# A change to a kernel

A Trainium2 kernel in raw Bass. Each change is traced through the code before it is run; then its result is given, and at the end why.

## The inputs

From the reference program:

~~~python
kernel_name = 'mk_seq_postln_d2_jaxref_r4_7ae0bc'
~~~

The reference program's inputs, by name, type and shape:

~~~text
L0_attn_x: float32 [2, 1024, 512]
L0_attn_cos: float32 [1024, 32]
L0_attn_sin: float32 [1024, 32]
L0_attn_Wq: float32 [512, 512]
L0_attn_Wk: float32 [512, 512]
L0_attn_Wv: float32 [512, 512]
L0_attn_Wo: float32 [512, 512]
L0_ffn_gate_up_packed: int32 [2816, 64]
L0_ffn_gate_up_scales: float16 [4, 2816]
L0_ffn_down_packed: int32 [512, 176]
L0_ffn_down_scales: float16 [11, 512]
L1_attn_Wq: float32 [32, 512]
L1_attn_Wk: float32 [32, 512]
L1_attn_Wog: float32 [512, 512]
L1_attn_Wig: float32 [512, 512]
L1_attn_Wo: float32 [512, 512]
L1_attn_g_norm_w: float32 [512]
L1_ffn_router_weight: float32 [512]
L1_ffn_router_bias: float32 [1]
L1_ffn_w1: float32 [512, 2048]
L1_ffn_b1: float32 [2048]
L1_ffn_w2: float32 [2048, 512]
L1_ffn_b2: float32 [512]
~~~

## The kernel

This version passes the check below. Parts that the changes do not touch are left out, as marked.

~~~python
from contextlib import ExitStack
import concourse.bass as bass
from concourse import mybir
F32 = mybir.dt.float32
F32R = mybir.dt.float32r
F16 = mybir.dt.float16
I32 = mybir.dt.int32
U16 = mybir.dt.uint16
ALU = mybir.AluOpType
ACT = mybir.ActivationFunctionType
AX = mybir.AxisListType
ds = bass.ds
P = 128
NB = 2
T = 1024
C = 512
KC = C // P
BLK = 512
TB = BLK // P
NBLK = NB * T // BLK
# ... lines 21 to 27 left out
        self.engine, self.sem, self.per_turn = engine, sem, per_turn
# ... lines 29 to 40 left out
def layer_norm_block(dve, n, r, st, mv, var, rstd, filler, s_r, s_st, s_ag, s_var, s_rstd, s_out):
# ... lines 42 to 49 left out
    dve.tensor_scalar(var[:, :], mv[:, :, 1], LN_EPS, None, ALU.add).then_inc(s_var, 1)
# ... lines 51 to 70 left out
        self.before = sb("before", [P, P])
# ... lines 72 to 106 left out
def linear_attention(nc, x, xT, wT, woT, x1, const):
    ctx, sems = ExitStack(), []
    ctx.callback(clear_semaphores, nc, sems)
    with ctx:
# ... lines 111 to 142 left out
        ps = ctx.enter_context(nc.psum_tensor("ps_attn", [P, 8, 512], F32))
# ... lines 144 to 211 left out
        def _(act):
            for c in range(KC):
                act.wait_ge(s_x0[c], START + 16)
                act.activation(xt_hi[0][:, c, :], xt_raw[0][:, c, :], ACT.Copy).then_inc(s_x0h, 1)
                act.wait_ge(s_kv_w[0][c], START + 16)
                act.activation(w_hi[0][:, c, :], w_raw[0][:, c, :], ACT.Copy).then_inc(s_kv_wh[0], 1)
            for c in range(KC):
                act.wait_ge(s_kv_w[1][c], START + 16)
                act.activation(w_hi[1][:, c, :], w_raw[1][:, c, :], ACT.Copy).then_inc(s_kv_wh[1], 1)
            with act.Fori(0, NB) as b:
                for h in range(2):
                    for t in range(TB):
# ... lines 224 to 229 left out
                        act.activation(v1[n % 2][:, :, 0:P], ps[:, PROJ + 2 * (n % 2) + 1, :].rearrange("p (g e) -> p g e", g=KC),
                                       ACT.Copy).then_inc(s_v, 1)
                        if t == 1:
# ... lines 233 to 237 left out
                            act.activation(xt_hi[1 - h][:, :, :], xt_raw[1 - h][:, :, :], ACT.Copy).then_inc(s_xth, 1)
# ... lines 239 to 242 left out
                for t in range(NT):
                    act.wait_ge(s_tp, START + NT * b + t + 1)
                    act.wait_ge(s_y, START + NT * b + max(0, t - 1))
                    act.activation(at_hi[t % 2][:, :, :], ps[:, TP + t % 2, :].rearrange("p (k n) -> p k n", k=KC),
                                   ACT.Copy).then_inc(s_ath, 1)
        @block.vector
        def _(dve):
# ... lines 250 to 267 left out
            with dve.Fori(0, NB) as b:
                steps.turn(b)
                for h in range(2):
                    for t in range(TB):
# ... lines 272 to 275 left out
                        dve.scalar_tensor_tensor(out=k[n % 2][:, :], in0=ps[:, PROJ + 2 * (n % 2), :], scalar=0.0,
                                                 in1=e_k[:, :], op0=ALU.max, op1=ALU.add).then_inc(s_k, 1)
                    for m in range(KC):
                        dve.wait_ge(s_eq, START + 8 * b + 4 * h + m + 1)
                        steps.done(dve.tensor_scalar(e_q[:, :], e_q[:, :], 1.0, None, ALU.min))
                        dve.scalar_tensor_tensor(out=q[h][:, m, :], in0=ps[:, QP + m % 2, :], scalar=0.0,
                                                 in1=e_q[:, :], op0=ALU.max, op1=ALU.add).then_inc(s_qr, 1)
# ... lines 283 to 292 left out
                for t in range(NT + 2):
                    if t < NT:
# ... lines 295 to 297 left out
                        for a in range(2):
                            ins = dve.tensor_scalar(z[:, 8 * a:8 * a + 8].rearrange("p (g h) -> p g h", g=2), num[:, a, :, P:P + HG], 1e-6, None, ALU.add)
# ... lines 300 to 314 left out
                    if 2 <= t:
# ... lines 316 to 319 left out
                        dve.tensor_tensor(r[u % 3][:, :], ps[:, YP + u % 2, :], x_res[u % 4][:, :], ALU.add).then_inc(s_r, 1)
# ... lines 321 to 324 left out
                        dve.tensor_scalar(var[u % 2][:, :], mv[u % 3][:, 1:2], LN_EPS, None, ALU.add).then_inc(s_var, 1)
# ... lines 326 to 442 left out
class FinishRows:
# ... lines 444 to 483 left out
    def take(self, act, b, y):
        act.wait_ge(self.s_r, START + TB * b)
        for t in range(TB):
            act.activation(self.y[:, t, :], y[:, t, :], ACT.Copy).then_inc(self.s_ye, 1)
# ... lines 488 to 492 left out
    def mean_square(self, dve, b):
        dve.wait_ge(self.s_ss, START + TB * b + TB)
        dve.tensor_scalar(self.ms[:, :], self.ss[:, :], 1.0 / C, RMS_EPS, ALU.mult, ALU.add).then_inc(self.s_ms, 1)
# ... lines 496 to 498 left out
    def add_residual(self, dve, b, t):
# ... lines 500 to 502 left out
        dve.scalar_tensor_tensor(out=self.r[:, t, :], in0=self.y[:, t, :], scalar=self.rms[:, t:t + 1],
                                 in1=self.x_res[:, t, :], op0=ALU.mult, op1=ALU.add).then_inc(self.s_r, 1)
# ... lines 505 to 507 left out
    def variance(self, dve, b):
# ... lines 509 to 513 left out
        dve.tensor_scalar(self.var[:, :], self.mv[:, :, 1], LN_EPS, None, ALU.add).then_inc(self.s_var, 1)
# ... lines 515 to 522 left out
def fp4_feed_forward(nc, x1, gu_packed, gu_scales, dn_packed, dn_scales, rows, const):
    ctx, sems = ExitStack(), []
    ctx.callback(clear_semaphores, nc, sems)
    with ctx:
# ... lines 527 to 554 left out
        ps = ctx.enter_context(nc.psum_tensor("ps_fp4", [P, 8, 512], F32))
        Y, G = 0, 4
# ... lines 557 to 593 left out
        def _(sp):
# ... lines 595 to 616 left out
            with sp.Fori(1, NBLK) as b:
                load(b, (b + 1) % NBLK)
                rows.store(sp, b - 1)
                rows.load_residual(sp, b)
            sp.wait_ge(rows.s_sto, START + 16 * (NBLK - 1))
            sp.wait_ge(s_x, START + 16 * (NBLK + 1))
        @block.scalar
        def _(act):
            act.wait_ge(s_gs, START + 16)
            act.activation(gu_scale[:, :, :], gu_scale16[:, :, :], ACT.Copy).then_inc(s_gsc, 1)
            act.wait_ge(s_gsc, START + 1)
            def x_high(n):
                for c in range(KC):
                    act.wait_ge(s_tp, START + KC * n + c + 1)
                    act.activation(xt_hi[:, c, :], ps[:, G + c, :], ACT.Copy).then_inc(s_xth, 1)
            def values(j, part):
                n = chunks.index((j, part))
                act.wait_ge(s_n2, START + n + 1)
                act.activation(gu_val[:, part * IT + j, :, :].rearrange("p k o -> p (k o)"),
                               nib[n % SLOTS][:, :].bitcast(F16)[:, 1:2 * C:2], ACT.Copy, scale=FP16_UNBIAS).then_inc(s_v, 1)
            def down_values(j):
# ... lines 638 to 642 left out
                act.activation(dn_val[j % 2][:, :], nib[n % SLOTS][:, :].bitcast(F16)[:, 1:2 * C:2], ACT.Copy,
                               scale=FP16_UNBIAS).then_inc(s_dv, 1)
            def first_group(b, j, part):
# ... lines 646 to 651 left out
                act.activation(acc[part][j % 2][:, :], ps[:, G, :], ACT.Copy,
# ... lines 653 to 657 left out
            def h_high(b, j):
                act.wait_ge(s_h, START + IT * b + j + 1)
                act.wait_ge(s_dn, START + IT * b + max(0, j - HS + 1))
                act.activation(h_hi[j % HS][:, :], h[j % 2][:, :], ACT.Copy).then_inc(s_hh, 1)
# ... lines 662 to 689 left out
            with act.Fori(1, NBLK) as b:
                run(b, False)
            take(NBLK - 1)
        @block.vector
        def _(dve):
# ... lines 695 to 697 left out
            dve.tensor_scalar(shift[:, :], lane[:, :], -1.0, 28.0, ALU.mult, ALU.add).then_inc(s_sh, 1)
# ... lines 699 to 725 left out
            def groups(b, j, part):
                u = 2 * (IT * b + j) + part
                a = acc[part][j % 2]
                for c in range(1, KC):
# ... lines 730 to 734 left out
                    dve.scalar_tensor_tensor(out=a[:, :], in0=ps[:, G + c, :], scalar=gu_scale[:, part * IT + j, c:c + 1],
                                             in1=a[:, :], op0=ALU.mult, op1=ALU.add).then_inc(s_acc, 1)
# ... lines 737 to 762 left out
            with dve.Fori(1, NBLK) as b:
                run(b, False)
        @block.gpsimd
        def _(pool):
# ... lines 767 to 789 left out
            with pool.Fori(1, NBLK) as b:
# ... lines 791 to 798 left out
        def _(pe):
# ... lines 800 to 853 left out
            with pe.Fori(1, NBLK) as b:
# ... lines 855 to 871 left out
def gated_attention_and_routing(nc, x2, wqkT, wogT, wigT, woT, norm_w, router_w, router_b, x3, score, rows,
# ... lines 873 to 876 left out
    with ctx:
# ... lines 878 to 886 left out
        K = 1024
# ... lines 888 to 895 left out
        AT_O_F, AT_O = arena.take(8 * K), arena.take(16 * K)
# ... lines 897 to 905 left out
        o_f = put("o_f", [P, KC, BLK], AT_O_F)
        o_hi = put("o_hi", [P, KC, BLK], AT_O, F32R)
        o_lo = put("o_lo", [P, KC, BLK], AT_O + 8 * K, F32R)
# ... lines 909 to 982 left out
        ps = ctx.enter_context(nc.psum_tensor("ps_gla", [P, 8, 512], F32))
        G, Y, F, A, O, S, OT = 0, 2, 3, 4, 5, 6, 7
# ... lines 985 to 993 left out
        s_x = [sem(f"gx_loaded{n}") for n in range(NBLK)]
# ... lines 995 to 1026 left out
        s_oh = sem("o_hi_done")
        s_ol = sem("o_lo_done")
        s_of = sem("o_joined")
        s_go = sem("go_done")
        s_sg = sem("gsilu_done")
        s_p = sem("p_ready")
# ... lines 1033 to 1094 left out
        LAST = NBLK - 1
# ... lines 1096 to 1113 left out
        def _(sp):
# ... lines 1115 to 1130 left out
            def chunk(n):
# ... lines 1132 to 1135 left out
                elif n == 2:
                    sp.wait_ge(s_qk, NBLK)
# ... lines 1138 to 1146 left out
            sp.wait_ge(rows.s_sto, START + 16 * NBLK)
# ... lines 1148 to 1160 left out
            sp.wait_ge(s_y, TB * NBLK)
# ... lines 1162 to 1165 left out
            sp.wait_ge(s_sto, 16 * TB * NBLK)
# ... lines 1167 to 1174 left out
                    sp.dma_start(m_raw[k % SLOTS][:, :, :], x3[2 * k:2 * k + 2, :, :].rearrange("t p c -> p t c")).then_inc(s_px[k % SLOTS], 16)
                if k >= 1:
                    sp.wait_ge(s_pout, 2 * k)
                    sp.dma_start(out[2 * k - 2:2 * k, :, :].rearrange("t p c -> p t c"), m_raw[(k - 1) % SLOTS][:, :, :]).then_inc(s_all[(k - 1) % SLOTS], 16)
            plain_stored(sp, NPL)
        @block.scalar
        def _(act):
            def weight_high(i):
                act.wait_ge(s_w[i], 32 if i == WQK else 16)
                act.activation(w_hi[i][:, :, :], w_raw[i][:, :, :], ACT.Copy).then_inc(s_wh, 1)
            def x_high(n, c):
                act.wait_ge(s_tp, KC * n + c + 1)
                act.activation(xt_hi[n % 2][:, c, :], ps[:, x_bank(n, c), :], ACT.Copy).then_inc(s_xth, 1)
            def take_qk(n):
                act.wait_ge(s_qk, n + 1)
                act.activation(qk_f[:, :], ps[:, F, :], ACT.Copy).then_inc(s_qkf, 1)
            def exponentials(n):
                tok = ps[:, A, :].rearrange("p (t f) -> p t f", t=TB)
                act.wait_ge(s_qx, n + 1)
                act.activation(kx[:, :, :], tok[:, :, DK:2 * DK], ACT.Exp, scale=-1.0).then_inc(s_ke, 1)
                act.activation(qx[:, :, :], qx[:, :, :], ACT.Exp).then_inc(s_qe, 1)
                act.wait_ge(s_ks, n + 1)
                act.activation(kx[:, :, :], ks[:, :, :], ACT.Exp).then_inc(s_k2, 1)
                act.wait_ge(s_k2, n + 1)
                act.activation(soft[:, :, :, :], kx[:, :, :].unsqueeze(2).to_broadcast([P, TB, REP, DK]), ACT.Ln, bias=1.0).then_inc(s_sp, 1)
            def decays(n):
                act.wait_ge(s_sum, n + 1)
                act.wait_ge(s_s, TB * n)
                act.activation(decay[:, :, :, :].rearrange("p a t d -> p (a t d)"), ps[:, F, :], ACT.Exp, scale=-1.0)
                act.activation(grow[:, :, :].rearrange("p t d -> p (t d)"), ps[:, F, 0:P], ACT.Exp)
                act.activation(dec[:, :], ps[:, A, D_COL:D_COL + TB], ACT.Exp, scale=-1.0).then_inc(s_dec, 1)
            def take_features(n, t):
                i = TB * n + t
                act.wait_ge(s_ftt, i + 1)
                act.wait_ge(s_pl, KC * n)
                if i >= 2:
                    act.wait_ge(s_o, i - 1)
                act.activation(pair_t[t % 2][:, :, :].rearrange("d a n -> d (a n)"), ps[0:2 * DK, F, 0:2 * P], ACT.Copy).then_inc(s_pt, 1)
                act.activation(q_parts[t % 2][:, :], ps[:, F, 2 * P:3 * P], ACT.Copy).then_inc(s_qh, 1)
            def state_high(n, t):
                i = TB * n + t
                act.wait_ge(s_s, i + 1)
                if i:
                    act.wait_ge(s_o, i)
                act.activation(s_parts[t % 2][:, :], state[t % 2][:, :], ACT.Copy).then_inc(s_sh, 1)
            def take_o(n, t):
                i = TB * n + t
                act.wait_ge(s_o, i + 1)
                act.wait_ge(s_ott, i)
                act.wait_ge(s_ss, i)
                act.activation(o_tok[:, :], ps[:, O, :], ACT.Copy).then_inc(s_ot, 1)
            def square_o(n, t):
                i = TB * n + t
                act.wait_ge(s_ot, i + 1)
                act.wait_ge(s_pl, KC * n)
                if n >= 2:
                    act.wait_ge(s_rms, n - 1)
                act.activation(junk_a[:, :], o_tok[:, :], ACT.Square, accum_out=ss[n % 2][:, t:t + 1]).then_inc(s_ss, 1)
            def o_high(n, t):
# ... lines 1234 to 1241 stand in the diff
                if m == 0:
                    act.wait_ge(s_pl, KC * n)
                    act.wait_ge(s_ss, TB * n + TB)
                elif m == 2:
                    act.wait_ge(s_o, TB * n + TB)
                elif m == 3:
                    act.wait_ge(s_ott, TB * n + TB)
                    act.wait_ge(s_ss, TB * n + TB)
                act.activation(sg[m][:, :], ps[:, G + m % 2, :], ACT.Silu).then_inc(s_sg, 1)
            def p_high(n, m):
                act.wait_ge(s_p, KC * n + m + 1)
                if n == 0 and m == 0:
                    act.wait_ge(rows.s_r, START + TB * NBLK)
                act.wait_ge(s_y, TB * n)
                act.activation(p_hi[:, m, :], sg[m][:, :], ACT.Copy).then_inc(s_ph, 1)
            def upper_half(n):
                act.wait_ge(m_w[n % SLOTS], 16 * (n // SLOTS + 1))
                if n < 2:
                    act.wait_ge(s_go, KC * LAST)
                elif n < 8:
                    act.wait_ge(s_go, KC * NBLK)
                elif n == 12:
                    act.wait_ge(s_p, KC * NBLK)
                elif n == 13:
                    act.wait_ge(s_sto, 16 * TB * NBLK)
                    act.wait_ge(s_dot, TB * NBLK)
                elif n == 15:
                    act.wait_ge(s_cnt, NB * (3 * NT8 - 1))
                else:
                    act.wait_ge(s_y, TB * NBLK)
                act.activation(m_hi[n][:, :, :], raw(n), ACT.Copy).then_inc(m_wh, 1)
            def pair_weights(b):
                act.wait_ge(s_sc, 2 * b + 2)
                tiles = slice(NT8 * b, NT8 * (b + 1))
                act.activation(pair[:, tiles, 1], routed[:, tiles], ACT.Sigmoid).then_inc(s_sig, 1)
            def take_scores(b, bank):
                act.wait_ge(s_bc, b + 1)
                act.activation(scores[b][:, :].rearrange("p (a n) -> p a n", a=2), ps[:, bank:bank + 2, :], ACT.Copy).then_inc(s_sb, 1)
            def selected_high(b):
                for c in range(KC):
                    act.wait_ge(m_tp, KC * b + c + 1)
                    act.activation(mxt_hi[:, c, :], ps[:, H + c, :], ACT.Copy).then_inc(m_xth, 1)
            rows.squares(act, LAST)
            weight_high(WQK)
            for c in range(KC):
                x_high(0, c)
            weight_high(WIG)
            take_qk(0)
            exponentials(0)
            weight_high(WOG)
            decays(0)
            for n in range(NBLK):
                for t in range(TB):
                    take_features(n, t)
                    if n < LAST:
                        x_high(n + 1, t)
                    elif t in (1, 2):
# ... lines 1299 to 1328 left out
            for b in range(NB):
                if b:
                    selected_high(b)
                for j in range(FT + 1):
                    if j < FT:
# ... lines 1334 to 1340 left out
                        act.activation(h_hi[j % HS][:, :], h[j % 2][:, :], ACT.Copy).then_inc(m_hh, 1)
# ... lines 1342 to 1348 left out
        def _(dve):
# ... lines 1350 to 1355 left out
            def softmax_and_sigmoid(n):
                dve.wait_ge(s_tok, n + 1)
                tok = ps[:, A, :].rearrange("p (t f) -> p t f", t=TB)
                dve.tensor_reduce(q_max[:, :], tok[:, :, 0:DK], AX.X, ALU.max).then_inc(s_qm, 1)
                dve.wait_ge(s_qm, n + 1)
                dve.tensor_tensor(qx[:, :, :], tok[:, :, 0:DK], q_max[:, :].unsqueeze(2).to_broadcast([P, TB, DK]),
                                  ALU.subtract).then_inc(s_qx, 1)
                dve.wait_ge(s_ke, n + 1)
                dve.tensor_scalar(kx[:, :, :], kx[:, :, :], 1.0, None, ALU.add).then_inc(s_k1, 1)
                dve.wait_ge(s_k1, n + 1)
                dve.reciprocal(ks[:, :, :], kx[:, :, :]).then_inc(s_ks, 1)
                dve.wait_ge(s_qe, n + 1)
                dve.tensor_reduce(q_sum[:, :], qx[:, :, :], AX.X, ALU.add).then_inc(s_qn, 1)
                dve.wait_ge(s_qn, 3 * n + 1)
                dve.reciprocal(q_inv[:, :], q_sum[:, :]).then_inc(s_qn, 1)
                dve.wait_ge(s_qn, 3 * n + 2)
                dve.tensor_tensor(qs[:, :, :], qx[:, :, :], q_inv[:, :].unsqueeze(2).to_broadcast([P, TB, DK]), ALU.mult).then_inc(s_qn, 1)
            def features(n):
                def copies(v):
                    return v.unsqueeze(2).to_broadcast([P, TB, REP, DK])
                dve.wait_ge(s_dec, n + 1)
                dve.wait_ge(s_qn, 3 * n + 3)
                dve.wait_ge(s_su, TB * n)
                dve.tensor_tensor(k_pair[:, :, 0, :], ks[:, :, :], grow[:, :, :], ALU.mult)
                dve.tensor_tensor(k_pair[:, :, 1, :], ks[:, :, :], decay[:, 1, :, :], ALU.mult)
                for a in range(2):
                    half = slice(a * HALF, (a + 1) * HALF)
                    dve.tensor_tensor(q_pair[half, :, a, :], qs[half, :, :], decay[half, 0, :, :], ALU.mult)
                dve.tensor_tensor(q_state[:, :, :, :], copies(qs[:, :, :]), copies(decay[:, 2, :, :]), ALU.mult)
                dve.tensor_tensor(k_end[:, :, :, :], copies(ks[:, :, :]), copies(decay[:, 3, :, :]), ALU.mult).then_inc(s_ft, 1)
            def q_low(n, t):
                i = TB * n + t
                dve.wait_ge(s_qh, i + 1)
                q = q_parts[t % 2]
                for a in (1, 3):
                    part = slice(a * DK, (a + 1) * DK)
                    ins = dve.tensor_tensor(q[part, :], ps[part, F, 2 * P:3 * P], q[part, :].bitcast(F32), ALU.subtract)
                ins.then_inc(s_ql, 1)
            def mask(n, t):
                i = TB * n + t
                dve.wait_ge(s_a, i + 1)
                if i >= 2:
                    dve.wait_ge(s_o, i - 1)
                dve.tensor_tensor(at[t % 2][:, :], ps[:, A, 0:P], const.upto[:, :], ALU.mult).then_inc(s_at, 1)
            def next_state(n, t):
                i = TB * n + t
                dve.wait_ge(s_su, i + 1)
                if i >= 2:
                    dve.wait_ge(s_sl, i - 1)
                if n % 2 == 0 and t == 0:
                    dve.tensor_copy(state[t % 2][:, :], ps[:, S, :]).then_inc(s_s, 1)
                else:
                    dve.wait_ge(s_s, i)
                    dve.scalar_tensor_tensor(out=state[t % 2][:, :], in0=state[1 - t % 2][:, :], scalar=dec[:, t:t + 1],
                                             in1=ps[:, S, :], op0=ALU.mult, op1=ALU.add).then_inc(s_s, 1)
            def state_low(n, t):
                i = TB * n + t
                dve.wait_ge(s_sh, i + 1)
                low = slice(P // 2, P)
                dve.tensor_tensor(s_parts[t % 2][low, :], state[t % 2][low, :], s_parts[t % 2][low, :].bitcast(F32),
                                  ALU.subtract).then_inc(s_sl, 1)
            def o_low(n, t):
                i = TB * n + t
                dve.wait_ge(s_oh, i + 1)
                dve.tensor_tensor(o_lo[:, :, t * P:(t + 1) * P], ps[:, OT, :].rearrange("p (m n) -> p m n", m=KC),
                                  o_hi[:, :, t * P:(t + 1) * P].bitcast(F32), ALU.subtract).then_inc(s_ol, 1)
            def mean_square(n):
                dve.wait_ge(s_ss, TB * n + TB)
                dve.wait_ge(s_rms, n)
                dve.tensor_scalar(ms[:, :], ss[n % 2][:, :], 1.0 / C, GLA_EPS, ALU.mult, ALU.add).then_inc(s_ms, 1)
            def gated(n, m):
                k = KC * n + m
                dve.wait_ge(s_sg, k + 1)
                dve.wait_ge(s_of, TB * n + TB)
                dve.tensor_tensor(sg[m][:, :], sg[m][:, :], o_f[:, m, :], ALU.mult).then_inc(s_p, 1)
            def residual(n, t):
                i = TB * n + t
                if t == 0:
                    dve.wait_ge(s_rms, n + 1)
                dve.wait_ge(s_y, i + 1)
                x = xs[n % XS]
                dve.scalar_tensor_tensor(out=x[:, t, :], in0=ps[:, y_bank(n, t), :], scalar=rms[n % 2][:, t:t + 1], in1=x[:, t, :],
                                         op0=ALU.mult, op1=ALU.add).then_inc(s_r, 1)
                dve.wait_ge(s_r, i + 1)
                dve.memset(filler[:, :], 0.0)
                dve.bn_stats(st[:, t, :], x[:, t, :]).then_inc(s_st, 1)
            def variance(n):
                dve.wait_ge(s_st, TB * n + TB)
                dve.memset(filler[:, :], 0.0)
                for t in range(TB):
                    dve.bn_aggr(mv[:, t, :], st[:, t, :]).then_inc(s_ag, 1)
                dve.wait_ge(s_ag, TB * n + TB)
                dve.tensor_scalar(var[:, :], mv[:, :, 1], LN_EPS, None, ALU.add).then_inc(s_var, 1)
            def normalise(n):
                dve.wait_ge(s_rstd, n + 1)
                x = xs[n % XS]
                for t in range(TB):
                    dve.tensor_scalar(x[:, t, :], x[:, t, :], mv[:, t, 0:1], rstd[:, t:t + 1], ALU.subtract,
                                      ALU.mult).then_inc(s_out, 1)
            def router(n):
                dve.wait_ge(s_out, TB * n + TB)
                dve.wait_ge(s_sc, n)
                if n == 0:
                    dve.wait_ge(s_rw, 32)
                    dve.wait_ge(s_wl, 1)
                for t in range(TB):
                    dve.wait_ge(s_dot, TB * n + t)
                    dve.tensor_tensor_reduce(out=router_junk[:, :], in0=xs[n % XS][:, t, :], in1=rw_sb[:, :], scale=1.0, scalar=0.0,
                                             op0=ALU.mult, op1=ALU.add, accum_out=dot[:, t:t + 1]).then_inc(s_dot, 1)
                dve.wait_ge(s_dot, TB * n + TB)
                dve.tensor_scalar(score[:, TB + TB * n:TB + TB * (n + 1)], dot[:, :], rb_sb[:, 0:1], None, ALU.add).then_inc(s_sc, 1)
            def lower_half(n):
                dve.wait_ge(m_wh, n + 1)
                dve.tensor_tensor(m_lo[n][:, :, :], raw(n), m_hi[n][:, :, :].bitcast(F32), ALU.subtract).then_inc(m_wl, 1)
            def diagonals(b):
                tiles = slice(NT8 * b, NT8 * (b + 1))
                dve.wait_ge(s_sc, 2 * b + 2)
                if b == 0:
                    dve.wait_ge(rows.s_sto, START + 16 * NBLK)
                else:
                    dve.wait_ge(s_sto, 16 * TB * LAST)
                    dve.wait_ge(s_dot, TB * LAST)
                dve.tensor_tensor(diag[b][:, :, :], const.ident[:, :].unsqueeze(1).to_broadcast([P, NT8, P]),
                                  routed[:, tiles].unsqueeze(2).to_broadcast([P, NT8, P]), ALU.mult).then_inc(s_diag, 1)
            def rank(b, t):
                k = (3 * NT8 - 1) * b + max(0, 3 * t - 1)
# ... lines 1482 to 1489 left out
                for a, (lo, hi, op) in enumerate(todo):
                    dve.tensor_scalar(junk[:, lo:hi], scores[b][:, lo:hi], s_t, None, op, ALU.add,
# ... lines 1492 to 1499 left out
                dve.scalar_tensor_tensor(out=row[b][:, t:t + 1], in0=counts[:, 0, t:t + 1], scalar=counts[:, 1, t:t + 1],
                                         in1=counts[:, 2, t:t + 1], op0=ALU.add, op1=ALU.add).then_inc(s_row, 1)
# ... lines 1502 to 1505 left out
            def plain_statistics(k):
# ... lines 1507 to 1516 left out
                dve.tensor_scalar(p_var[k % 2][:, :], p_mv[k % 2][:, :, 1], LN_EPS / 4, None, ALU.add).then_inc(s_pvar, 1)
# ... lines 1518 to 1523 left out
            def selected_residual(b):
# ... lines 1525 to 1527 left out
                for t in range(TB):
                    dve.wait_ge(m_b2, 2 * TB * b + t + 1)
                    dve.scalar_tensor_tensor(out=xsel[b][:, t, :], in0=b2_sb[:, :], scalar=sel[b][:, t, 1:2], in1=xsel[b][:, t, :],
                                             op0=ALU.mult, op1=ALU.add).then_inc(m_b2, 1)
            def add_outputs(b):
                for t in range(TB):
                    dve.wait_ge(m_yt, TB * b + t + 1)
                    dve.wait_ge(m_b2, 2 * TB * b + TB + t + 1)
                    dve.scalar_tensor_tensor(out=xsel[b][:, t, :], in0=ps[:, MY + t, :], scalar=sel[b][:, t, 1:2], in1=xsel[b][:, t, :],
                                             op0=ALU.mult, op1=ALU.add).then_inc(m_r, 1)
# ... lines 1538 to 1551 left out
            for n in range(NBLK):
# ... lines 1553 to 1570 left out
                mean_square(n)
                if n < LAST:
                    softmax_and_sigmoid(n + 1)
                if 0 < n < LAST:
                    normalise(n - 1)
                if n == 2:
                    router(1)
                    diagonals(0)
                gated(n, 0)
                gated(n, 1)
                if n < LAST:
                    features(n + 1)
                else:
                    rank(0, 7)
                if n == 2:
                    rank(0, 0)
                elif n == 1:
                    router(0)
                gated(n, 2)
                if n == 2:
                    rank(0, 1)
                gated(n, 3)
                if n == 2:
                    rank(0, 2)
            variance(2)
            lower_half(0)
            lower_half(1)
            normalise(2)
            router(2)
            residual(LAST, 0)
            residual(LAST, 1)
            selected_low(0)
            residual(LAST, 2)
            lower_half(2)
            residual(LAST, 3)
            variance(LAST)
            normalise(LAST)
            router(LAST)
            diagonals(1)
            for n in range(3, 6):
                lower_half(n)
            for t in range(NT8):
                rank(1, t)
                lower_half(6 + t)
            for n in range(6 + NT8, NCH):
                lower_half(n)
            dve.wait_ge(m_b2l, 16)
            for b in range(NB):
                for k in range(NPB * b, NPB * (b + 1) + 1):
                    if k < NPB * (b + 1):
                        plain_statistics(k)
                    if k > NPB * b:
                        plain_normalise(k - 1)
                selected_residual(b)
                if b + 1 < NB:
                    selected_low(b + 1)
                add_outputs(b)
# ... lines 1628 to 1639 stand in the diff
                    pool.wait_ge(s_r, TB * (n - 1))
                pool.tensor_tensor(rms[n % 2][:, :], ms[:, :], const.minus_half[:, :], ALU.pow).then_inc(s_rms, 1)
            def inverse_std(n):
                pool.wait_ge(s_var, n + 1)
                pool.tensor_tensor(rstd[:, :], var[:, :], const.minus_half[:, :], ALU.pow).then_inc(s_rstd, 1)
            def p_low(n, m):
                pool.wait_ge(s_ph, KC * n + m + 1)
                pool.tensor_tensor(p_lo[:, m, :], sg[m][:, :], p_hi[:, m, :].bitcast(F32), ALU.subtract).then_inc(s_pl, 1)
            def scatter_pairs(b, t):
                pool.indirect_dma_start(pairs[b], bass.IndirectOffsetOnAxis(ap=row[b][:, t:t + 1], axis=0),
                                        pair[:, NT8 * b + t, :], None).then_inc(s_scat, 16)
            def load_selected(b):
                pool.wait_ge(s_scat, 16 * NT8 * (b + 1))
                pool.dma_start(sel[b][:, :, :], selected(b)).then_inc(s_pr, 16)
            def gather(b, t):
                pool.wait_ge(s_sto, 16 * TB * 2 * (b + 1))
                pool.indirect_dma_start(xsel[b][:, t, :], None, x3[0:NT8 * (b + 1)].rearrange("n p c -> (n p) c"),
                                        bass.IndirectOffsetOnAxis(ap=sel[b][:, t, 0:1].bitcast(I32), axis=0)).then_inc(s_sel, 16)
            def store_selected(b, t):
                pool.indirect_dma_start(out.rearrange("n p c -> (n p) c"), bass.IndirectOffsetOnAxis(ap=sel[b][:, t, 0:1].bitcast(I32), axis=0),
                                        xsel[b][:, t, :], None).then_inc(s_fin, 16)
            def plain_rstd(k):
                pool.wait_ge(s_pvar, k + 1)
                pool.tensor_tensor(p_rstd[k % 2][:, :], p_var[k % 2][:, :], const.minus_half[:, 0:2], ALU.pow).then_inc(s_prstd, 1)
            def selected_rstd(b):
                pool.wait_ge(m_vr, b + 1)
                pool.tensor_tensor(m_rstd[:, :], m_var[:, :], const.minus_half[:, :], ALU.pow).then_inc(m_rs, 1)
            def between(b, j):
                if b == 0:
                    if j == ROUTE:
                        pool.wait_ge(s_row, 2 * NT8)
                    if ROUTE <= j < ROUTE + 4:
                        scatter_pairs(1, 2 * (j - ROUTE))
                        scatter_pairs(1, 2 * (j - ROUTE) + 1)
                    if j == ROUTE + 4:
                        load_selected(1)
                    if j == ROUTE + 5:
                        pool.wait_ge(s_pr, 16)
                    if ROUTE + 5 <= j < ROUTE + 7:
                        gather(1, 2 * (j - ROUTE - 5))
                        gather(1, 2 * (j - ROUTE - 5) + 1)
                    if PLAIN <= j < PLAIN + NPB:
                        plain_rstd(j - PLAIN)
                else:
                    if j == 2:
                        selected_rstd(0)
                    if j == 4:
                        pool.wait_ge(m_out, TB)
                        plain_stored(pool, NPB)
                    if 4 <= j < 4 + TB:
                        store_selected(0, j - 4)
                    if PLAIN <= j < PLAIN + NPB:
                        plain_rstd(NPB + j - PLAIN)
            PLAIN = 10
            ROUTE = 7
            pool.memset(q_pair[:, :, :, :], 0.0).then_inc(s_zero, 1)
            pool.iota(pair[:, :, 0].bitcast(I32), pattern=[[P, NB * NT8]], base=0, channel_multiplier=1).then_inc(s_id, 1)
            rows.inverse_rms(pool, LAST)
            pool.wait_ge(s_wh, WOG + 1)
            pool.tensor_tensor(w_lo[WOG][:, :, :], w_raw[WOG][:, :, :], w_hi[WOG][:, :, :].bitcast(F32), ALU.subtract).then_inc(s_wlp, 1)
            rows.inverse_std(pool, LAST)
            def scatter(b, t):
                if t == 0:
                    pool.wait_ge(s_sig, b + 1)
                    pool.wait_ge(s_id, 1)
                pool.wait_ge(s_row, NT8 * b + t + 1)
# ... lines 1706 to 1712 stand in the diff
                                scatter(0, u)
                        scatter(0, 3 + t)
                if 0 < n < LAST:
                    inverse_std(n - 1)
                elif n == 0:
                    pool.wait_ge(s_nw, 16)
                    pool.wait_ge(s_w[WO], 16)
                    pool.tensor_tensor(w_raw[WO][:, :, :], w_raw[WO][:, :, :], nw[:, :].unsqueeze(2).to_broadcast([P, KC, C]),
                                       ALU.mult).then_inc(s_fold, 1)
                inverse_rms(n)
                p_low(n, 0)
                p_low(n, 1)
                if n == LAST:
                    scatter(0, 7)
                p_low(n, 2)
                p_low(n, 3)
                if n == 0:
                    pool.wait_ge(s_fold, 1)
                    pool.tensor_copy(w_hi[WO][:, :, :], w_raw[WO][:, :, :]).then_inc(s_fold, 1)
                    pool.wait_ge(s_fold, 2)
                    pool.tensor_tensor(w_lo[WO][:, :, :], w_raw[WO][:, :, :], w_hi[WO][:, :, :].bitcast(F32), ALU.subtract).then_inc(s_wlp, 1)
            inverse_std(2)
            pool.wait_ge(s_pr0, 16)
            for t in range(TB):
                gather(0, t)
            inverse_std(LAST)
            for b in range(NB):
                for j in range(FT):
                    pool.wait_ge(m_hh, FT * b + j + 1)
                    pool.wait_ge(m_y, (FT - 1) * b + max(0, j - HS + 1))
                    if j == 0:
                        pool.wait_ge(m_yt, TB * b)
                    pool.tensor_tensor(h_lo[j % HS][:, :], h[j % 2][:, :], h_hi[j % HS][:, :].bitcast(F32), ALU.subtract).then_inc(m_hl, 1)
                    between(b, j)
            selected_rstd(1)
            plain_stored(pool, NPL)
            for t in range(TB):
                pool.wait_ge(m_out, TB + t + 1)
                store_selected(1, t)
            pool.wait_ge(s_fin, 16 * TB * NB)
        @block.tensor
        def _(pe):
            def transpose_x(n, c):
                if c == 0:
                    pe.wait_ge(s_x[n], 16)
                if n == 1:
                    pe.wait_ge(s_xtl, KC * n + c)
                elif c >= 2:
                    pe.wait_ge(s_xtl, KC * n + c - 1)
                elif n:
                    pe.wait_ge(s_sg, KC * (n - 1) - 1 + c)
                for t in range(TB):
                    ins = pe.transpose(ps[:, x_bank(n, c), t * P:(t + 1) * P], xs[n % XS][:, t, c * P:(c + 1) * P], const.ident[:, :])
                ins.then_inc(s_tp, 1)
            def project_qk(n):
                pe.wait_ge(s_xtl, KC * n + KC)
                pe.wait_ge(s_ql, TB * n)
                pe.wait_ge(s_pt, TB * n)
                if n == 0:
                    pe.wait_ge(s_wl, 1)
                for c in range(KC):
                    ins = three_products(pe, ps[:, F, :], w_hi[WQK][:, c, :], w_lo[WQK][:, c, :], xt_hi[n % 2][:, c, :], xt_lo[n % 2][:, c, :],
                                         c == 0, c == KC - 1)
                ins.then_inc(s_qk, 1)
            def transpose_qk(n):
                pe.wait_ge(s_qkf, n + 1)
                pe.wait_ge(s_at, TB * n)
                for t in range(TB):
                    ins = pe.transpose(ps[:, A, t * P:(t + 1) * P], qk_f[:, t * P:(t + 1) * P], const.ident[:, :])
                ins.then_inc(s_tok, 1)
            def gate_sums(n):
                pe.wait_ge(s_sp, n + 1)
                for a, m in enumerate((const.within, const.to_half, const.upto, const.before)):
                    pe.matmul(ps[:, F, a * P:(a + 1) * P], m[:, :], soft[:, :, 0, :], start=True, stop=True)
                for t in range(TB):
                    ins = pe.matmul(ps[:, A, D_COL + t:D_COL + t + 1], soft[:, t, :, :].rearrange("p r d -> p (r d)"),
                                    const.ones[:, 0:1], start=True, stop=True)
                ins.then_inc(s_sum, 1)
            def transpose_features(n, t):
                i = TB * n + t
                pe.wait_ge(s_ft, n + 1)
                pe.wait_ge(s_pt, i)
                pe.wait_ge(s_ql, i)
                pe.transpose(ps[0:2 * DK, F, 0:P], k_pair[:, t, :, :].rearrange("p a d -> p (a d)"), const.ident[:, :])
                pe.transpose(ps[0:2 * DK, F, P:2 * P], q_pair[:, t, :, :].rearrange("p a d -> p (a d)"), const.ident[:, :])
                pe.transpose(ps[:, F, 2 * P:3 * P], q_state[:, t, :, :].rearrange("p r d -> p (r d)"), const.ident[:, :]).then_inc(s_ftt, 1)
            def update(n, t):
                i = TB * n + t
                pe.wait_ge(s_s, i)
                if n == LAST and t == 0:
                    pe.wait_ge(s_sb, 1)
                pe.matmul(ps[:, S, :], k_end[:, t, :, :].rearrange("p r d -> p (r d)"), xs[n % XS][:, t, :], start=True, stop=True).then_inc(s_su, 1)
            def scores(n, t):
                i = TB * n + t
                pe.wait_ge(s_pt, i + 1)
                pe.wait_ge(s_at, i)
                pe.wait_ge(s_dec, n + 1)
                pe.matmul(ps[:, A, 0:P], pair_t[t % 2][:, 0, :], pair_t[t % 2][:, 1, :], start=True, stop=True).then_inc(s_a, 1)
            def outputs(n, t):
                i = TB * n + t
                first = n % 2 == 0 and t == 0
                pe.wait_ge(s_at, i + 1)
                pe.wait_ge(s_ot, i)
                ins = pe.matmul(ps[:, O, :], at[t % 2][:, :], xs[n % XS][:, t, :], start=True, stop=first)
                if not first:
                    pe.wait_ge(s_ql, i + 1)
                    pe.wait_ge(s_sl, i)
                    ins = pe.matmul(ps[:, O, :], q_parts[t % 2][:, :], s_parts[1 - t % 2][:, :], start=False, stop=True)
                ins.then_inc(s_o, 1)
            def transpose_o(n, t):
# ... lines 1823 to 1828 stand in the diff
            def gate_x(n, m):
                k = KC * n + m
                if m >= 2:
                    pe.wait_ge(s_sg, k - 1)
                elif n < LAST and n:
                    pe.wait_ge(s_xtl, KC * (n + 1) + 3 + m)
                elif n == LAST:
                    pe.wait_ge(s_sg, k - 1)
                if n == 0 and m == 0:
                    pe.wait_ge(s_wl, 2)
                for c in range(KC):
                    three_products(pe, ps[:, G + m % 2, :], w_hi[WIG][:, c, m * P:(m + 1) * P], w_lo[WIG][:, c, m * P:(m + 1) * P],
                                   xt_hi[n % 2][:, c, :], xt_lo[n % 2][:, c, :], c == 0, False)
            def gate_o(n, m):
                if m == 0:
                    pe.wait_ge(s_ol, TB * n + TB)
                    pe.wait_ge(s_wlp, 1)
                for c in range(KC):
                    ins = three_products(pe, ps[:, G + m % 2, :], w_hi[WOG][:, c, m * P:(m + 1) * P], w_lo[WOG][:, c, m * P:(m + 1) * P],
                                         o_hi[:, c, :], o_lo[:, c, :], False, c == KC - 1)
                ins.then_inc(s_go, 1)
            def project_out(n, t):
                i = TB * n + t
                if n == 0 and t == 0:
                    pe.wait_ge(s_wlp, 2)
                if n < LAST:
                    pe.wait_ge(s_r, i)
                else:
                    pe.wait_ge(s_r, max(i - 1, TB * n))
                if t == 0:
                    pe.wait_ge(s_pl, KC * n + KC)
                    pe.wait_ge(s_ot, TB * n + TB)
                for c in range(KC):
                    ins = three_products(pe, ps[:, y_bank(n, t), :], p_hi[:, c, t * P:(t + 1) * P], p_lo[:, c, t * P:(t + 1) * P],
                                         w_hi[WO][:, c, :], w_lo[WO][:, c, :], c == 0, c == KC - 1)
                ins.then_inc(s_y, 1)
            def selected_transposes(b):
# ... lines 1866 to 1871 stand in the diff
                    if b:
                        pe.wait_ge(m_g, FT * b - KC + c + 1)
                    for t in range(TB):
                        ins = pe.transpose(ps[:, H + c, t * P:(t + 1) * P], xsel[b][:, t, c * P:(c + 1) * P], const.ident[:, :])
                    ins.then_inc(m_tp, 1)
            def up(b, j):
                if j < 4:
                    pe.wait_ge(m_xtl, KC * b + KC)
                else:
                    pe.wait_ge(m_g, FT * b + j - 3)
                n = chunks.index((W1, j // 2))
                if b == 0:
                    lower_done(pe, n)
                for c in range(KC):
                    ins = three_products(pe, ps[:, H + j % 4, :], m_hi[n][:, c, (j % 2) * P:(j % 2 + 1) * P], m_lo[n][:, c, (j % 2) * P:(j % 2 + 1) * P],
                                         mxt_hi[:, c, :], mxt_lo[:, c, :], c == 0, c == KC - 1)
                ins.then_inc(m_h1, 1)
            def down(b, j):
                pe.wait_ge(m_hh, FT * b + j + 1)
                pe.wait_ge(m_hl, FT * b + j + 1)
                n = chunks.index((W2, j // 2))
                if b == 0:
                    lower_done(pe, n)
                if b == 0 and j == 0:
                    pe.wait_ge(s_sb, NB)
                    pe.wait_ge(s_r, TB * NBLK)
                for t in range(TB):
                    if j == 0 and b:
                        pe.wait_ge(m_r, TB * (b - 1) + t + 1)
                    ins = three_products(pe, ps[:, MY + t, :], h_hi[j % HS][:, t * P:(t + 1) * P], h_lo[j % HS][:, t * P:(t + 1) * P],
                                         m_hi[n][:, j % 2, :], m_lo[n][:, j % 2, :], j == 0, j == FT - 1)
                    if j == FT - 1:
                        ins.then_inc(m_yt, 1)
                if j < FT - 1:
                    ins.then_inc(m_y, 1)
            def broadcast_scores(b, bank):
                pe.wait_ge(s_diag, b + 1)
                if b == 0:
                    pe.wait_ge(s_ot, TB * LAST)
                    pe.wait_ge(s_s, TB * LAST)
                else:
                    pe.wait_ge(s_r, TB * NBLK)
                for a in range(2):
                    ins = pe.matmul(ps[:, bank + a, :], const.ones[:, :], diag[b][:, 4 * a:4 * a + 4, :].rearrange("p a n -> p (a n)"),
                                    start=True, stop=True)
                ins.then_inc(s_bc, 1)
            for c in range(KC):
                transpose_x(0, c)
            project_qk(0)
            gate_x(0, 0)
            transpose_qk(0)
            gate_x(0, 1)
            gate_sums(0)
            for n in range(NBLK):
                for t in range(TB):
                    transpose_features(n, t)
                    if n < LAST:
                        transpose_x(n + 1, t)
# ... lines 1930 to 2036 left out
~~~

## The check

Each version is built for the chip and then run in the instruction-level simulator with its race detector on. The run must end, and the outputs must be finite and agree with the reference within bounds. A version can fail by a data race, a semaphore race, a deadlock, NaN or inf, wrong values, a read of memory that it has not written, or a refusal by the build. The simulator fills memory that was never written with NaN and refuses most reads of bytes that still belong to an earlier tile. The race detector takes semaphore waits and drains, with what follows from them, as order. Queue order serves between TensorE's matmuls and transposes, except in the row-tile case below; on another engine it does not order a compute instruction's write after an earlier compute instruction's read, whatever the distance. It also counts as data races, when nothing orders them, two engines on one PSUM bank and 32-partition quadrant, reads included; two matmuls from different row tiles of one tiling mode into one bank and quadrant; and two Pool instructions in which different Q7 cores both read or both write the same 16 partitions, the cores being counted from each operand's start partition. A wait on an engine's compute instruction covers its earlier compute instructions. Most reads of SBUF or PSUM bytes last written under another tensor's name are refused, padding included.

## Change 1, to the kernel above

~~~diff
--- before.py
+++ after.py
@@ -1234,8 +1234,9 @@
                 i = TB * n + t
                 act.wait_ge(s_ott, i + 1)
                 act.wait_ge(s_go, KC * n)
-                act.wait_ge(s_of, TB * n)
                 act.activation(o_hi[:, :, t * P:(t + 1) * P], ps[:, OT, :].rearrange("p (m n) -> p m n", m=KC), ACT.Copy).then_inc(s_oh, 1)
+                act.wait_ge(s_p, KC * n)
+                act.activation(o_f[:, :, t * P:(t + 1) * P], ps[:, OT, :].rearrange("p (m n) -> p m n", m=KC), ACT.Copy).then_inc(s_of, 1)
             def silu(n, m):
                 k = KC * n + m
                 act.wait_ge(s_go, k + 1)
@@ -1628,12 +1629,6 @@
                 layer_norm_block(dve, b, xsel[b], m_st, m_mv, m_var, m_rstd, m_filler, m_r, s_mst, m_ag, m_vr, m_rs, m_out)
         @block.gpsimd
         def _(pool):
-            def join_o(n, t):
-                i = TB * n + t
-                pool.wait_ge(s_ol, i + 1)
-                pool.wait_ge(s_p, KC * n)
-                tile = slice(t * P, (t + 1) * P)
-                pool.tensor_tensor(o_f[:, :, tile], o_hi[:, :, tile].bitcast(F32), o_lo[:, :, tile].bitcast(F32), ALU.add).then_inc(s_of, 1)
             def inverse_rms(n):
                 pool.wait_ge(s_ms, n + 1)
                 if n >= 2:
@@ -1706,7 +1701,6 @@
                 scatter_pairs(b, t)
             for n in range(NBLK):
                 for t in range(TB):
-                    join_o(n, t)
                     if n == LAST:
                         if t == 0:
                             for u in range(3):
@@ -1823,6 +1817,7 @@
                 i = TB * n + t
                 pe.wait_ge(s_ot, i + 1)
                 pe.wait_ge(s_ol, i)
+                pe.wait_ge(s_of, i)
                 for m in range(KC):
                     ins = pe.transpose(ps[:, OT, m * P:(m + 1) * P], o_tok[:, m * P:(m + 1) * P], const.ident[:, :])
                 ins.then_inc(s_ott, 1)
@@ -1866,6 +1861,7 @@
                 pe.wait_ge(s_sel, 16 * TB * (b + 1))
                 if b == 0:
                     pe.wait_ge(s_ol, TB * NBLK)
+                    pe.wait_ge(s_of, TB * NBLK)
                     pe.wait_ge(s_ot, TB * NBLK)
                     pe.wait_ge(s_s, TB * NBLK)
                 for c in range(KC):
~~~

### Trace

1. The hunks, in order.
 - `o_high` (ACT): drops `act.wait_ge(s_of, TB * n)`. After the `o_hi` copy it adds a wait on `s_p` and a second read of `ps[:, OT, :]` into `o_f`, incrementing `s_of`.
 - Pool: `join_o` goes, with its waits on `s_ol` (i+1) and `s_p` (KC*n), its reads of `o_hi`/`o_lo` and its write of `o_f`.
 - Pool loop: the call goes.
 - `transpose_o` (PE): adds `pe.wait_ge(s_of, i)`.
 - `selected_transposes(0)` (PE): adds `pe.wait_ge(s_of, TB * NBLK)`.

2. Operands. `o_f` is put without a dtype argument, [P, 4, 512]; the slice for tile t is [P, 4, 128]. The source is bank 7 (OT = 7) viewed as [P, 4, 128]. ScalarE may read PSUM and write SBUF, and the same source view already feeds the `o_hi` copy. The shapes match and no space is added.

3. Counts of `s_of`. It gains one increment per tile, 16 in all, now from ACT alone. `gated(n, m)` waits for `TB * n + TB`: 4, 8, 12, 16. The last PE wait is TB * NBLK = 16. All are reachable, and no second engine increments it.

4. Does the new write of `o_f` overrun the previous block's readers? For n = 0 the wait is `s_p` >= 0. For n = 1 it is 4, which `gated(0, 0..3)` supplies after reading `o_f`. For n = 3 it is 12. `dve.tensor_tensor(sg[m][:, :], sg[m][:, :], o_f[:, m, :], ALU.mult).then_inc(s_p, 1)` closes this.

5. Does dropping the `s_of` wait before `o_hi` leave a reader open? That wait protected `join_o`'s read of the old `o_hi`, and that read is gone. PE's `gate_o` reads are covered by `act.wait_ge(s_go, KC * n)`. DVE's `o_low` reads of `o_hi` precede `gate_o`, which waits for `s_ol`. `o_lo` has likewise lost its Pool reader.

6. Does PE overwrite bank 7 before ACT's second read? At i = 1, `transpose_o` waits for `s_ol` >= 1 and `s_of` >= 1, so both earlier reads are over. At i = 15 both values are 15. After the last tile, `selected_transposes(0)` waits for 16 on both before its own transposes. PE against either reader is ordered.

7. Can the new waits form a cycle? PE's tile i needs only tile i-1's copy. The new ACT wait for n = 1 needs all four `gated(0, m)`, which need the `silu(0, m)` results. `p_high(0, 3)` on ACT already waits for `s_p` >= 4. The calls placing it before `o_high(1, 0)` are left out, so this stays unproved, but no cycle appears in the printed lines.

8. Are the two readers of bank 7 ordered against each other? At i = 0, ACT runs the `o_hi` copy, which increments `s_oh` to 1, then passes `s_p` >= 0 and reads `ps[:, OT, :]` again for `o_f`. DVE's `o_low(0, 0)` waits only for `s_oh` >= 1, then reads `ps[:, OT, :]` in its subtract. The increment that admits DVE belongs to the instruction before ACT's second read, so both can read bank 7 on all four quadrants together. The Trainium skill's PSUM page states that ScalarE and VectorE reads of one bank and quadrant collide, and the check counts reads as well.

9. Could another line order the pair? ACT's path to the `o_f` copy has waits on `s_ott`, `s_go` and `s_p`. At i = 0 the last two are 0, and `s_ott` = 1 precedes both reads. None reaches `s_ol` of the same tile. In a middle trip, i = 5, `s_p` >= 4 is satisfied by block 0 and says nothing about `o_low(1, 1)`. At i = 15, `s_p` >= 12 concerns block 2. In the other direction, `o_low` has no `s_of` wait; the first printed DVE wait on it is in `gated`. PE's `s_of` wait guards only the next tile's transposes. The DVE and ACT calls between are partly left out, and a hidden interleaving might order some tile by chance, but nothing printed does it for any tile.

10. Before the change ACT finished its only read of bank 7 before raising `s_oh`, and Pool formed `o_f` from SBUF. The second PSUM read is thus the new exposure. In values it is sound: `o_f` receives the full transposed output, close to `o_hi + o_lo`.

11. Ranking: the values, counts and `o_f` reuse close, and the possible cycle has no support. The unordered ACT and DVE reads of bank 7 begin with tile 0 and recur for each of the 16 tiles. The forecast is a data race reported as a PSUM bank conflict.

Verdict before the run: it fails with a data race (chance of passing: 4 in 100).

### Result

The version failed with a data race.

~~~text
PsumBankConflict: PSUM bank conflict (core 0): DVE READ(ps_gla) and the earlier Activation READ(ps_gla) both use PSUM bank 7, partitions 0-31, and nothing orders them: the earlier instruction is Activation instruction #369 and engine DVE is only synchronized with Activation instructions through #368.
Prior Instruction I-5634 : ACT Activation wait:S[p_ready]>=0 out=[dt.float32@o_f_5358_set:[[2048, 128], [512, 4], [1, 128]]] in=[dt.float32@ps_gla_set+3584:[[4096, 128], [1, 512]], 0, 1, 0] func=ActivationFunctionType.Copy  update:S[o_joined]++1
Current Instruction I-6460 : DVE TensorTensor wait:S[o_hi_done]>=1 out=[dt.float32r@o_lo_5360_set:[[2048, 128], [512, 4], [1, 128]]] in=[dt.float32@ps_gla_set+3584:[[4096, 128], [1, 512]], dt.float32@o_hi_5359_set:[[2048, 128], [512, 4], [1, 128]]] op=AluOpType.subtract  update:S[o_lo_done]++1
~~~

## Trying a fix

Step 8 found this fault. Activation #369 is its `o_f` copy at tile 0, behind `s_p` >= 0; DVE is synchronized only through #368, the `o_hi` copy behind `s_oh` >= 1. A repair must let `o_low` start only after `s_of` >= i + 1; waiting there also orders later users of `s_ol`.

~~~diff
--- before.py
+++ after.py
@@ -1419,4 +1419,5 @@
                 i = TB * n + t
                 dve.wait_ge(s_oh, i + 1)
+                dve.wait_ge(s_of, i + 1)
                 dve.tensor_tensor(o_lo[:, :, t * P:(t + 1) * P], ps[:, OT, :].rearrange("p (m n) -> p m n", m=KC),
                                   o_hi[:, :, t * P:(t + 1) * P].bitcast(F32), ALU.subtract).then_inc(s_ol, 1)
~~~

Both ACT reads of bank 7 now end before the DVE read, and the next transposes still wait for `s_ol`. The counts run 1 to 16 and are reachable. The new risk is a cycle: the `o_f` copy needs `s_p` >= KC * n, so DVE must run `gated(n - 1, 3)` before `o_low(n, 0)`. The printed loop likely does so, though the `o_low` calls are left out. A hidden arena conflict over `o_f` is the smaller risk. Chance of passing: 84 in 100.

The patched version passed the check.

The run confirms that the race is gone and that the cycle over `s_p` does not arise; the patched version was not run on a chip. The patch cures the fault and keeps the whole change. It gives up any start of `o_low` before the `o_f` copy ends. The forecast's DVE call order was a guess at left-out lines. PE's `s_of` waits now look implied by `s_ol`; no run tested dropping them. The try's "must" was too strong: the pair needs an order, in either direction. A wait by ACT for `s_ol` >= i + 1 in `o_high`, before the `o_f` copy, would also order the two reads; that was not run, and whether it is free of a cycle rests on left-out call order.

## Why change 1 failed

The rule is in the check as stated and in the Trainium skill's PSUM page: two engines on one bank and quadrant collide, reads included. Before the change, ACT's sole read of the tile's bank ended before `s_oh` rose, and Pool built `o_f` from SBUF.

A chip would be harmed where the reads overlap: the page measured ScalarE-read with VectorE-read raising `PSUM_COLLISION`, with mostly wrong data. This kernel on a chip: not run.

The trace in hindsight. Step 8 decided it, and step 9 held in finding no other order for the pair. Recounted: 16 `s_of` increments, `gated` waits 4, 8, 12, 16, and `s_p` thresholds 4 at i = 5 and 12 at i = 15. Step 7 rested on left-out call order, and the first run stopped at the race without settling it. The patched version keeps the `s_p` wait before the `o_f` copy, now also ahead of `o_low`, and passes, so that wait causes no deadlock there.

To carry over. When a change adds an access to a PSUM bank after an increment that already releases another engine to that bank, check which instruction carries that increment. Accesses by two engines to one bank and quadrant need an order, even where both are reads.
